# A change to a kernel

A Trainium2 kernel in raw Bass. Each change is traced through the code before it is run; then its result is given, and at the end why.

## The kernel

This version passes the check below. Parts that the changes do not touch are left out, as marked.

~~~python
from contextlib import ExitStack
import concourse.bass as bass
from concourse import mybir
P = 128
ALU = mybir.AluOpType
ACT = mybir.ActivationFunctionType
F32 = mybir.dt.float32
AX_X = mybir.AxisListType.X
LN_EPS = 1e-5
DEN_EPS = 1e-6
def build(nc, x, wq, bq, wk, bk, wv, bv, wc, we, wo, bo, gamma, beta, w_r, w_k, w_v, mu_r, mu_k, out):
    NB, S, D = x.shape
    NC = S // P
    KD = D // P
    G, HD = 4, 16
    KV = G * HD
    HALF = P // 2
    T = NB * P
    assert D == 256 and NB == 4 and KV == wk.shape[1] and NC % 2 == 0
    def chunk_at(dram, start):
        return dram.rearrange("b t d -> b (t d)")[:, bass.ds(start, P * D)].rearrange("b (t d) -> t b d", d=D)
    with ExitStack() as ctx:
        def sb(name, *shape):
            return ctx.enter_context(nc.sbuf_tensor(name, [P, *shape], F32))
        def sem(name):
            return ctx.enter_context(nc.semaphore(name))
        def bank(name):
            return ctx.enter_context(nc.psum_tensor(name, [P, 512], F32))
        ps_x = [bank("ps_x0"), bank("ps_x1")]
        ps_y = [bank("ps_y0"), bank("ps_y1")]
        ps_z = [bank("ps_z0"), bank("ps_z1")]
        ps_w = [bank("ps_w0"), bank("ps_w1")]
        ident = sb("ident", P)
        tri = sb("tri", P)
        causal = sb("causal", HALF)
        head_ones = sb("head_ones", 32)
        head_rep = sb("head_rep", 2 * NB, P)
        spread = sb("spread", 2, P)
        row_mask = sb("row_mask", 2)
        neg_half, ln_eps = sb("neg_half", NB), sb("ln_eps", NB)
        ones64, wait_carrier = sb("ones64", P), sb("wait_carrier", 1)
        wc_in, we_in, wk_in, wv_in = sb("wc_in", 64), sb("we_in", 64), sb("wk_in", KD, KV), sb("wv_in", KD, KV)
        bkv_col = sb("bkv_col", 2)
        ffn_in = [sb(f"ffn_in{i}", KD, D) for i in range(3)]
        wq_sb = sb("wq_sb", KD, 2, P)
        wo_sb = sb("wo_sb", 2, D)
        bq_col, neg_bq, bq_1 = sb("bq_col", 2), sb("neg_bq", 2), sb("bq_1", 2)
        gamma_bc, beta_bc, bo_bc = sb("gamma_bc", D), sb("beta_bc", D), sb("bo_bc", D)
        mu_r_col, mu_k_col = sb("mu_r_col", KD), sb("mu_k_col", KD)
        wcT, wkvT, cewe, bkv_lhs = sb("wcT", 64), sb("wkvT", 2, D), sb("cewe", KV), sb("bkv_lhs", 2, P)
        wkv_sb, bkv_bc = sb("wkv_sb", KD, 2 * KV), sb("bkv_bc", 2 * KV)
        wrT, wkT, wvT = sb("wrT", KD, D), sb("wkT", KD, D), sb("wvT", KD, D)
        x_in = [sb(f"x_in{i}", NB, D) for i in range(2)]
        a_tok = [sb(f"a_tok{i}", NB, D) for i in range(2)]
        xb_tok = [sb(f"xb_tok{i}", NB, D) for i in range(2)]
        stats0, mv0, rstd0 = sb("stats0", NB, 6), sb("mv0", NB, 2), sb("rstd0", NB)
        aT = sb("aT", KD, T)
        eq, qf = sb("eq", 2, T), [sb(f"qf{i}", 2, T) for i in range(2)]
        kb, ek = sb("kb", NB, KV), sb("ek", NB, KV)
        v_tok = sb("v_tok", NB, KV)
        v_pad = [sb(f"v_pad{i}", 2, NB, G, 2, HD) for i in range(2)]
        v_half = sb("v_half", NB, 2, KV)
        kf = sb("kf", NB * G, 2, HD)
        kfT = sb("kfT", 2, T)
        ksum, ksum_carry = sb("ksum", T), sb("ksum_carry", NB)
        prod = sb("prod", 2, T)
        denT, den, rden, rdenT, rden_bc = sb("denT", T), sb("den", NB, 16), sb("rden", NB, 16), sb("rdenT", T), sb("rden_bc", 2, T)
        dstate = sb("dstate", NB, 2, P)
        state = [sb(f"state{i}", NB, 2, P) for i in range(2)]
        probs = sb("probs", 2, 2, 512)
        oT = sb("oT", 2, NB, 2, HALF)
        y_tok, t_tok, x2_tok, z_tok = sb("y_tok", NB, D), sb("t_tok", NB, D), sb("x2_tok", NB, D), sb("z_tok", NB, D)
        stats1, mv1, rstd1 = sb("stats1", NB, 6), sb("mv1", NB, 2), sb("rstd1", NB)
# ... lines 74 to 82 left out
        s_st0, s_rs0, s_a, s_xb, s_ab = sem("stats0_done"), sem("rstd0_done"), sem("a_ready"), sem("xbeta_ready"), sem("abo_ready")
        s_aT_ps, s_aT = sem("aT_ps"), sem("aT_ready")
        s_q_ps, s_nq, s_eq, s_qf = sem("q_ps"), sem("negq"), sem("expq"), sem("qf_ready")
        s_kv_ps, s_kv, s_ek, s_ekm, s_kf = sem("kv_ps"), sem("kv_ready"), sem("expk"), sem("expk_min"), sem("kf_ready")
        s_kT_ps, s_kT, s_ks_ps, s_ks, s_carry = sem("kT_ps"), sem("kT_ready"), sem("ksum_ps"), sem("ksum_ready"), sem("carry_ready")
        s_dS_ps, s_dS, s_mid, s_next = sem("dstate_ps"), sem("dstate_ready"), sem("state_mid"), sem("state_next")
        s_prod, s_den_ps, s_denT, s_dtok_ps, s_den, s_rden = (
            sem("prod_ready"), sem("den_ps"), sem("denT_ready"), sem("dtok_ps"), sem("den_ready"), sem("rden_ready"))
        s_rT_ps, s_rT, s_rb_ps, s_rb = sem("rdenT_ps"), sem("rdenT_ready"), sem("rdenbc_ps"), sem("rdenbc_ready")
        s_sc, s_pr, s_o, s_oT = sem("scores_ps"), sem("probs_ready"), sem("o_ps"), sem("oT_ready")
        s_y_ps, s_y, s_st1, s_rs1, s_t, s_x2 = (
            sem("y_ps"), sem("y_ready"), sem("stats1_done"), sem("rstd1_done"), sem("t_ready"), sem("x2_ready"))
        s_st2, s_rs2, s_nb, s_z = sem("stats2_done"), sem("rstd2_done"), sem("nbias2_ready"), sem("z_ready")
        s_zT_ps, s_zcar, s_zT, s_dz, s_xk, s_xr = (
            sem("zT_ps"), sem("zshift_ready"), sem("zT_ready"), sem("dz_ready"), sem("xk_ready"), sem("xr_ready"))
        s_k_ps, s_rl, s_ka, s_r_ps, s_th, s_v_ps, s_gt, s_out = (
            sem("k_ps"), sem("relu_ready"), sem("kact_ready"), sem("r_ps"), sem("tanh_ready"), sem("v_ps"),
            sem("gated_ready"), sem("out_ready"))
        first = lambda c: isinstance(c, int) and c == 0
        def steps(eng, step, mix_only):
            step(0, 0, False, False)
            with eng.Fori(0, NC // 2 - 1) as pair:
                step(2 * pair + 1, 1, True, False)
                step(2 * pair + 2, 0, True, False)
            step(NC - 1, 1, True, True)
            mix_only(NC - 1, 1)
        block = ctx.enter_context(nc.Block())
        WEIGHT_DMAS = 0
        loads = [(wc_in[0:64, :], wc), (we_in[0:64, :], we),
                 (wk_in[:], wk.rearrange("(k p) n -> p k n", p=P)), (wv_in[:], wv.rearrange("(k p) n -> p k n", p=P)),
                 (bkv_col[0:64, 0:1], bk.rearrange("(n o) -> n o", o=1)),
# ... lines 114 to 128 left out
        WEIGHT_DMAS = len(loads)
# ... lines 130 to 132 left out
            def load(n, p):
                sp.dma_start(x_in[p][:], chunk_at(x, n * P * D)).then_inc(x_loaded[p], 16)
            def load_ahead(c, p):
                sp.wait_ge(s_xb, c + 1)
                sp.wait_ge(s_a, 4 * c + 4)
                load(c + 2, p)
            def store(m):
                sp.wait_ge(s_out, 2 * m + 3)
                sp.dma_start(chunk_at(out, m * P * D), out_tok[:]).then_inc(out_stored, 16)
# ... lines 142 to 156 left out
        def _(pool):
            links = [0]
            def link(ins):
                links[0] += 1
                ins.then_inc(pool_link, 1)
                pool.wait_ge(pool_link, links[0])
# ... lines 163 to 179 left out
            rep = head_rep[:].rearrange("p r (n d) -> p r n d", d=HD)
            link(nc.gpsimd.affine_select(out=rep, in_=rep, compare_op=ALU.is_ge, fill=0.0, base=0,
                                         pattern=[[0, 2 * NB], [-16, 8], [0, HD]], channel_multiplier=1))
            link(nc.gpsimd.affine_select(out=rep, in_=rep, compare_op=ALU.is_ge, fill=0.0, base=15,
                                         pattern=[[0, 2 * NB], [16, 8], [0, HD]], channel_multiplier=-1))
            link(nc.gpsimd.memset(spread[:], 0.0))
            spr = spread[0:16, :, :].rearrange("p a (n d) -> p a n d", d=HD)
            link(nc.gpsimd.affine_select(out=spr, in_=spr, compare_op=ALU.not_equal, fill=1.0, base=0,
                                         pattern=[[-8, 2], [-1, 8], [0, HD]], channel_multiplier=1))
            link(nc.gpsimd.memset(ln_eps[:], LN_EPS))
            nc.gpsimd.memset(out_tok[:, 0, 0:1], 0.0).then_inc(s_out, 1)
            nc.gpsimd.memset(neg_half[:], -0.5).then_inc(pool_const, 1)
            pool.wait_ge(pool_const, 1)
            def rstd(dst, mv, eps, stats_done, stats_value, done, value):
                pool.wait_ge(stats_done, stats_value)
                nc.gpsimd.tensor_tensor(dst[:], mv[:, :, 1], eps[:], ALU.add).then_inc(done, 1)
                pool.wait_ge(done, value)
                nc.gpsimd.tensor_tensor(dst[:], dst[:], neg_half[:], ALU.pow).then_inc(done, 1)
            def norm_x(n):
                rstd(rstd0, mv0, ln_eps, s_st0, 8 * n + 8, s_rs0, 2 * n + 1)
            def add_beta(n, p):
                if not isinstance(n, int) or n >= 2:
                    pool.wait_ge(s_x2, 4 * n - 4)
                nc.gpsimd.tensor_tensor(xb_tok[p][:], x_in[p][:], beta_bc[:].unsqueeze(1).to_broadcast([P, NB, D]),
                                        ALU.add).then_inc(s_xb, 1)
            def add_bo(c, p):
                pool.wait_ge(s_aT_ps, 2 * c + 2)
                nc.gpsimd.tensor_tensor(a_tok[p][:], a_tok[p][:], bo_bc[:].unsqueeze(1).to_broadcast([P, NB, D]),
                                        ALU.add).then_inc(s_ab, 1)
            def mix_norms(m):
                rstd(rstd1, mv1, ln_eps, s_st1, 8 * m + 8, s_rs1, 2 * m + 1)
                rstd(rstd2, mv2, ln_eps, s_st2, 8 * m + 8, s_rs2, 2 * m + 1)
            def finish(m):
                pool.wait_ge(out_stored, 16 * m + 16)
                for i in range(2):
                    pool.wait_ge(s_gt, 2 * m + i + 2)
                    nc.gpsimd.tensor_tensor(out_tok[:, 2 * i:2 * i + 2, :],
                                            gated[:, i].rearrange("p (b d) -> p b d", b=2),
                                            x2_tok[:, 2 * i:2 * i + 2, :], ALU.add).then_inc(s_out, 1)
            def states(n, p):
                pool.wait_ge(s_dS, n + 1)
                if not first(n):
                    pool.wait_ge(s_next, n)
                nc.gpsimd.tensor_tensor(state[p][:, :, 1, :], state[p][:, :, 0, :], dstate[:, :, 0, :],
                                        ALU.add).then_inc(s_mid, 1)
                nc.gpsimd.tensor_tensor(state[1 - p][:, :, 0, :], state[p][:, :, 0, :], dstate[:, :, 1, :],
                                        ALU.add).then_inc(s_next, 1)
            def step(c, p, mix, last):
                if not last:
                    norm_x(c + 1)
                if mix:
                    mix_norms(c - 1)
                if not last:
                    add_bo(c + 1, 1 - p)
                    add_beta(c + 1, 1 - p)
                    states(c + 1, 1 - p)
                if mix:
                    finish(c - 1)
            def mix_only(m, p):
                mix_norms(m)
                finish(m)
            pool.wait_ge(weights_in, 16 * WEIGHT_DMAS)
            pool.wait_ge(dve_const, 1)
            norm_x(0)
            add_bo(0, 0)
            add_beta(0, 0)
            states(0, 0)
            steps(pool, step, mix_only)
        @block.tensor
        def _(pe):
            mm, tr = nc.tensor.matmul, nc.tensor.transpose
# ... lines 251 to 261 left out
            pe.wait_ge(prep_sb, 1)
            mm(ps_x[1][0:64, 128:128 + KV], wcT[0:64, :], we_in[0:64, :], start=True, stop=True).then_inc(prep_ps, 1)
            pe.wait_ge(prep_sb, 2)
            pe.wait_ge(bias_lhs, 1)
# ... lines 266 to 268 left out
                       cewe[0:64, :], start=True, stop=True)
            for i in range(2):
                last = mm(ps_y[1][:, 256 + i * KV:256 + (i + 1) * KV], bkv_lhs[0:64, i, :], cewe[0:64, :],
                          start=True, stop=True)
            last.then_inc(prep_ps, 1)
            pe.wait_ge(prep_sb, 3)
            def transpose_a(n, p):
                pe.wait_ge(s_a, 4 * n + 4)
                for k in range(KD):
                    for b in range(NB):
                        last = tr(ps_x[k][:, b * P:(b + 1) * P], a_tok[p][:, b, k * P:(k + 1) * P], ident[:])
                    last.then_inc(s_aT_ps, 1)
            def queries(n):
                pe.wait_ge(s_aT, 2 * n + 2)
                for a in range(2):
                    for k in range(KD):
                        last = mm(ps_x[a][:, :], wq_sb[:, k, a, :], aT[:, k, :], start=(k == 0), stop=(k == KD - 1))
                    last.then_inc(s_q_ps, 1)
            def keys_values(n):
                pe.wait_ge(s_qf, 2 * n + 2)
                for b in range(NB):
                    for k in range(KD):
                        last = mm(ps_x[0][:, b * P:(b + 1) * P], aT[:, k, b * P:(b + 1) * P], wkv_sb[:, k, :],
                                  start=(k == 0), stop=(k == KD - 1))
                last.then_inc(s_kv_ps, 1)
            def out_projection(m):
                pe.wait_ge(s_oT, 2 * m + 2)
                pe.wait_ge(s_gt, 2 * m + 1)
                for b in range(NB):
                    for a in range(2):
                        last = mm(ps_w[b // 2][:, (b % 2) * D:(b % 2 + 1) * D], oT[:, a, b, :, :], wo_sb[:, a, :],
                                  start=(a == 0), stop=(a == 1))
                    if b % 2:
                        last.then_inc(s_y_ps, 1)
            def key_sums(n):
                pe.wait_ge(s_kf, 2 * n + 2)
                if not first(n):
                    pe.wait_ge(s_rb, 2 * n)
                for b in range(NB):
                    last = tr(ps_x[0][:, b * P:(b + 1) * P], kf[:, b * G:(b + 1) * G, :, :], ident[:])
                last.then_inc(s_kT_ps, 1)
                for b in range(NB):
                    last = mm(ps_x[1][:, b * P:(b + 1) * P], kf[:, b * G:(b + 1) * G, :, :], tri[:], start=True, stop=True)
                last.then_inc(s_ks_ps, 1)
                pe.wait_ge(s_kv, 5 * n + 5)
                if not first(n):
                    pe.wait_ge(s_pr, 8 * n)
                for b in range(NB):
                    last = mm(ps_z[1][:, b * P:(b + 1) * P], kf[:, b * G:(b + 1) * G, :, :], v_half[:, b, :, :],
                              start=True, stop=True)
                last.then_inc(s_dS_ps, 1)
            def scores(c, p, b):
                if b == 0:
                    pe.wait_ge(s_kT, 2 * c + 2)
                    pe.wait_ge(s_mid, c + 1)
                    if not first(c):
                        pe.wait_ge(s_oT, 2 * c)
                else:
                    pe.wait_ge(s_pr, 8 * c + 2 * b)
                for pair in range(2):
                    if pair:
                        from_state(c, p, b, 0)
                        pe.wait_ge(s_sc, 16 * c + 4 * b + 2)
                    for g in (2 * pair, 2 * pair + 1):
                        for j in range(2):
                            for u in range(2):
                                rows, t0 = slice(32 * g, 32 * g + 32), b * P + HALF * u
                                col = (pair * 2 + j) * P
                                last = mm(ps_z[g % 2][HALF * u:HALF * u + HALF, col:col + P], kfT[rows, j, t0:t0 + HALF],
                                          qf[p][rows, :, t0:t0 + HALF], start=True, stop=True, skip_group_check=True)
                        last.then_inc(s_sc, 1)
            def from_state(c, p, b, u):
                t0 = b * P + HALF * u
                mm(ps_y[u][:, b * P:(b + 1) * P], state[p][:, b, u, :], qf[p][:, :, t0:t0 + HALF], start=(b == 0),
                   stop=False, skip_group_check=True)
            def outputs(c, p, b):
                pe.wait_ge(s_pr, 8 * c + 2 * b + 2)
                from_state(c, p, b, 1)
                cols = slice(b * P, (b + 1) * P)
                for j in range(2):
                    for u in range(2):
                        rows = slice(HALF * u, HALF * u + HALF)
                        for g in range(G):
                            col = (g // 2 * 2 + j) * P
                            last = mm(ps_y[u][32 * g:32 * g + 32, cols], v_pad[p][rows, j, b, g, :, :],
                                      probs[rows, b % 2, g % 2, col:col + P], start=False, stop=(j == 1),
                                      skip_group_check=True)
                last.then_inc(s_o, 1)
            def denominators(c):
                pe.wait_ge(s_prod, c + 1)
                if not first(c):
                    pe.wait_ge(s_y, 2 * c)
                for a in range(2):
                    last = mm(ps_w[0][32 * a:32 * a + 32, :], head_ones[:], prod[:, a, :], start=True, stop=True)
                last.then_inc(s_den_ps, 1)
            def denominators_by_token(c):
                pe.wait_ge(s_denT, c + 1)
                for b in range(NB):
                    last = tr(ps_w[1][:, b * P:(b + 1) * P], denT[:, b * P:(b + 1) * P], ident[:])
                last.then_inc(s_dtok_ps, 1)
            def reciprocals(c, mix):
                if mix:
                    pe.wait_ge(s_zT, 2 * c)
                pe.wait_ge(s_rden, c + 1)
                for b in range(NB):
                    last = tr(ps_w[0][0:16, b * P:(b + 1) * P], rden[:, b, :], ident[:])
                last.then_inc(s_rT_ps, 1)
            def spread_reciprocals(c, last_chunk):
                if not last_chunk:
                    pe.wait_ge(s_kv, 5 * c + 7)
                pe.wait_ge(s_rT, c + 1)
                for a in range(2):
                    mm(ps_x[a][:, :], spread[0:16, a, :], rdenT[0:16, :], start=True, stop=True).then_inc(s_rb_ps, 1)
            def transpose_z(m, c):
                pe.wait_ge(s_z, 4 * m + 4)
                if c is not None:
                    pe.wait_ge(s_den, c + 1)
                for k in range(KD):
                    for b in range(NB):
                        last = tr(ps_w[k][:, b * P:(b + 1) * P], z_tok[:, b, k * P:(k + 1) * P], ident[:])
                    last.then_inc(s_zT_ps, 1)
            def mix_k(m, c):
                pe.wait_ge(s_xk, 2 * m + 2)
                if c is not None:
                    pe.wait_ge(s_rT, c + 1)
                for n in range(2):
                    for k in range(KD):
                        last = mm(ps_w[n][:, :], wkT[:, k, n * P:(n + 1) * P], xk[:, k, :, :], start=(k == 0),
                                  stop=(k == KD - 1))
                    last.then_inc(s_k_ps, 1)
            def mix_r(m, c):
                pe.wait_ge(s_xr, 2 * m + 2)
                if c is None:
                    pe.wait_ge(s_rb, 2 * m + 2)
                    pe.wait_ge(s_th, 2 * m)
                elif c == NC - 1 if isinstance(c, int) else False:
                    pe.wait_ge(s_rb, 2 * c + 2)
                else:
                    pe.wait_ge(s_ks, 4 * c + 8)
                for b in range(NB):
                    for k in range(KD):
                        last = mm(ps_x[b // 2][:, (b % 2) * D:(b % 2 + 1) * D], xr[:, k, b, :], wrT[:, k, :],
                                  start=(k == 0), stop=(k == KD - 1))
                    if b % 2:
                        last.then_inc(s_r_ps, 1)
            def mix_v(m):
                pe.wait_ge(s_ka, 2 * m + 2)
                for b in range(NB):
                    for k in range(KD):
                        last = mm(ps_w[b // 2][:, (b % 2) * D:(b % 2 + 1) * D], k_act[:, k, b * P:(b + 1) * P],
                                  wvT[:, k, :], start=(k == 0), stop=(k == KD - 1))
                    if b % 2:
                        last.then_inc(s_v_ps, 1)
            def step(c, p, mix, last):
                scores(c, p, 0)
                if mix:
                    out_projection(c - 1)
                scores(c, p, 1)
                outputs(c, p, 0)
                if not last:
                    transpose_a(c + 1, 1 - p)
                denominators(c)
                scores(c, p, 2)
                outputs(c, p, 1)
                if not last:
                    queries(c + 1)
                denominators_by_token(c)
                scores(c, p, 3)
                outputs(c, p, 2)
                if mix:
                    transpose_z(c - 1, c)
                if not last:
                    keys_values(c + 1)
                reciprocals(c, mix)
                outputs(c, p, 3)
                spread_reciprocals(c, last)
                if not last:
                    key_sums(c + 1)
                if mix:
                    mix_k(c - 1, c)
                    mix_r(c - 1, c)
                    mix_v(c - 1)
            def mix_only(m, p):
                out_projection(m)
                transpose_z(m, None)
                mix_k(m, None)
                mix_r(m, None)
                mix_v(m)
            transpose_a(0, 0)
            queries(0)
            keys_values(0)
            key_sums(0)
            steps(pe, step, mix_only)
        @block.scalar
        def _(act):
            def copy(dst, src, **kw):
                return nc.scalar.activation(dst, src, ACT.Copy, **kw)
            act.wait_ge(prep_ps, 1)
            copy(wcT[0:64, :], ps_x[1][0:64, 0:64])
            copy(wkvT[0:64, :, :].rearrange("p i n -> p (i n)"), ps_x[0][0:64, :]).then_inc(prep_sb, 1)
            act.wait_ge(prep_ps, 2)
            copy(cewe[0:64, :], ps_x[1][0:64, 128:128 + KV]).then_inc(prep_sb, 1)
            copy(wrT[:].rearrange("p k n -> p (k n)"), ps_w[0][:, :])
            copy(wkT[:].rearrange("p k n -> p (k n)"), ps_w[1][:, :])
            copy(wvT[:].rearrange("p k n -> p (k n)"), ps_y[0][:, :], scale=0.5)
            act.wait_ge(prep_ps, 3)
            copy(wkv_sb[:].rearrange("p k n -> p (k n)"), ps_y[1][:, 0:256])
            copy(bkv_bc[:], ps_y[1][:, 256:384]).then_inc(prep_sb, 1)
            def a_out(n):
                for k in range(KD):
                    act.wait_ge(s_aT_ps, 2 * n + k + 1)
                    copy(aT[:, k, :], ps_x[k][:, :]).then_inc(s_aT, 1)
            def queries(n):
                for a in range(2):
                    act.wait_ge(s_q_ps, 2 * n + a + 1)
                    nc.scalar.activation(eq[:, a, :], ps_x[a][:, :], ACT.Relu, bias=neg_bq[:, a:a + 1],
                                         scale=-1.0).then_inc(s_nq, 1)
                for a in range(2):
                    act.wait_ge(s_nq, 2 * n + a + 1)
                    nc.scalar.activation(eq[:, a, :], eq[:, a, :], ACT.Exp, scale=-1.0).then_inc(s_eq, 1)
            def keys(n):
                act.wait_ge(s_kv, 5 * n + 1)
                nc.scalar.activation(ek[:], kb[:], ACT.Exp).then_inc(s_ek, 1)
            def key_sums(n):
                act.wait_ge(s_kT_ps, n + 1)
                for j in range(2):
                    copy(kfT[:, j, :], ps_x[0][:, :], scale=row_mask[:, j:j + 1]).then_inc(s_kT, 1)
                act.wait_ge(s_ks_ps, n + 1)
                if not first(n):
                    act.wait_ge(s_carry, n)
                for b in range(NB):
                    nc.scalar.activation(ksum[:, b * P:(b + 1) * P], ps_x[1][:, b * P:(b + 1) * P], ACT.Identity,
                                         bias=ksum_carry[:, b:b + 1]).then_inc(s_ks, 1)
                act.wait_ge(s_ks, 4 * n + 4)
                copy(ksum_carry[:], ksum[:].rearrange("p (b t) -> p b t", b=NB)[:, :, P - 1]).then_inc(s_carry, 1)
            def step(c, p, mix, last):
                if not last:
                    a_out(c + 1)
                act.wait_ge(s_den_ps, c + 1)
                copy(denT[0:64, :], ps_w[0][0:64, :]).then_inc(s_denT, 1)
                if not last:
                    queries(c + 1)
                if mix:
                    normalise_z(c - 1)
                    shift_z(c - 1)
                if not last:
                    keys(c + 1)
                act.wait_ge(s_rT_ps, c + 1)
                copy(rdenT[0:16, :], ps_w[0][0:16, :]).then_inc(s_rT, 1)
                for a in range(2):
                    act.wait_ge(s_rb_ps, 2 * c + a + 1)
                    copy(rden_bc[:, a, :], ps_x[a][:, :]).then_inc(s_rb, 1)
                if not last:
                    key_sums(c + 1)
                if mix:
                    channel(c - 1)
# ... lines 525 to 530 left out
            def shift_z(m):
                copy(zT[:, :, :, 0], zT[:, :, :, P]).then_inc(s_zcar, 1)
                act.wait_ge(s_zcar, m + 1)
                if not first(m):
                    act.wait_ge(s_xr, 2 * m)
                for k in range(KD):
                    act.wait_ge(s_zT_ps, 2 * m + k + 1)
                    copy(zT[:, k, :, 1:P + 1], ps_w[k][:, :].rearrange("p (b t) -> p b t", b=NB)).then_inc(s_zT, 1)
            def channel(m):
                for n in range(2):
# ... lines 541 to 545 left out
            def mix_only(m, p):
                normalise_z(m)
                shift_z(m)
                channel(m)
# ... lines 550 to 556 left out
        def _(dve):
            V = nc.vector
            for t in (*v_pad, v_half, zT, ksum_carry, state[0], denT):
                V.memset(t[:], 0.0)
            V.memset(ones64[:], 1.0).then_inc(s_gt, 1)
            dve.wait_ge(pool_const, 1)
            dve.wait_ge(weights_in, 16 * WEIGHT_DMAS)
            for j in range(2):
                V.tensor_reduce(row_mask[:, j:j + 1], head_ones[:, j:8:2], AX_X, ALU.add)
            V.tensor_scalar(neg_bq[:], bq_col[:], -1.0, None, ALU.mult)
            V.tensor_scalar(bq_1[:], bq_col[:], 1.0, None, ALU.add).then_inc(dve_const, 1)
            dve.wait_ge(dve_const, 1)
            for i in range(2):
                last = V.tensor_scalar(bkv_lhs[0:64, i, :], ones64[0:64, :], bkv_col[0:64, i:i + 1], None, ALU.mult)
            last.then_inc(bias_lhs, 1)
            def row_stats(src, stats, mv, done, c):
                for b in range(NB):
                    V.bn_stats(stats[:, b, :], src[:, b, :]).then_inc(done, 1)
                dve.wait_ge(done, 8 * c + NB)
                V.memset(wait_carrier[:], 0.0)
                for b in range(NB):
                    V.bn_aggr(mv[:, b, :], stats[:, b, :]).then_inc(done, 1)
            def norm_x(c, p):
                dve.wait_ge(x_loaded[p], 8 * c + (16 if p == 0 else 8))
                row_stats(x_in[p], stats0, mv0, s_st0, c)
            def norm_x_scale(c, p):
                dve.wait_ge(s_st0, 8 * c + 8)
                dve.wait_ge(s_rs0, 2 * c + 2)
                for b in range(NB):
                    V.tensor_scalar(a_tok[p][:, b, :], x_in[p][:, b, :], mv0[:, b, 0:1], rstd0[:, b:b + 1], ALU.subtract,
                                    ALU.mult).then_inc(s_a, 1)
            def keys_values(n, p):
                dve.wait_ge(s_kv_ps, n + 1)
                kv = ps_x[0][:, :].rearrange("p (b n) -> p b n", b=NB)
                bias = bkv_bc[:].unsqueeze(1).to_broadcast([P, NB, 2 * KV])
                V.tensor_tensor(kb[:], kv[:, :, 0:KV], bias[:, :, 0:KV], ALU.add).then_inc(s_kv, 1)
                V.tensor_tensor(v_tok[:], kv[:, :, KV:2 * KV], bias[:, :, KV:2 * KV], ALU.add).then_inc(s_kv, 1)
                dve.wait_ge(s_kv, 5 * n + 2)
                V.tensor_copy(v_half[:, :, 1, :], v_tok[:])
                V.tensor_copy(v_half[0:HALF, :, 0, :], v_tok[0:HALF]).then_inc(s_kv, 1)
                for j in range(2):
                    V.tensor_copy(v_pad[p][:, j, :, :, j, :].rearrange("p b g d -> p (b g) d"),
                                  v_tok[:].rearrange("p b (g d) -> p (b g) d", d=HD)).then_inc(s_kv, 1)
                dve.wait_ge(s_ek, n + 1)
                V.tensor_scalar(ek[:], ek[:], 1.0, None, ALU.min).then_inc(s_ekm, 1)
                dve.wait_ge(s_ekm, n + 1)
                for j in range(2):
                    V.scalar_tensor_tensor(out=kf[:, :, j, :], in0=kb[:].rearrange("p b (g d) -> p (b g) d", d=HD),
                                           scalar=1.0, in1=ek[:].rearrange("p b (g d) -> p (b g) d", d=HD),
                                           op0=ALU.add, op1=ALU.max).then_inc(s_kf, 1)
            def queries(n, p):
                for a in range(2):
                    dve.wait_ge(s_eq, 2 * n + a + 1)
                    V.scalar_tensor_tensor(out=qf[p][:, a, :], in0=ps_x[a][:, :], scalar=bq_1[:, a:a + 1],
                                           in1=eq[:, a, :], op0=ALU.add, op1=ALU.max).then_inc(s_qf, 1)
            def add_residual(m, p):
                dve.wait_ge(s_ab, m + 1)
                for i in range(2):
                    dve.wait_ge(s_y_ps, 2 * m + i + 1)
                    V.tensor_tensor(y_tok[:, 2 * i:2 * i + 2, :], ps_w[i][:, :].rearrange("p (b d) -> p b d", b=2),
                                    a_tok[p][:, 2 * i:2 * i + 2, :], ALU.add).then_inc(s_y, 1)
                dve.wait_ge(s_y, 2 * m + 2)
                row_stats(y_tok, stats1, mv1, s_st1, m)
            def state_increment(c):
                dve.wait_ge(s_dS_ps, c + 1)
                if not first(c):
                    dve.wait_ge(s_next, c)
                V.tensor_tensor(dstate[:].rearrange("p b u (g j d) -> p (b u g) j d", g=G, j=2),
                                ps_z[1][:, :].rearrange("p (r d) -> p r d", d=HD).unsqueeze(2).to_broadcast([P, 32, 2, HD]),
                                head_rep[:].rearrange("p r (g j d) -> p (r g) j d", g=G, j=2),
                                ALU.mult).then_inc(s_dS, 1)
            def denominator_terms(c, p):
                dve.wait_ge(s_ks, 4 * c + 4)
                dve.wait_ge(s_qf, 2 * c + 2)
                V.tensor_tensor(prod[:], qf[p][:], ksum[:].unsqueeze(1).to_broadcast([P, 2, T]), ALU.mult).then_inc(s_prod, 1)
            def mask(c, b):
                if not (first(c) and b < 2):
                    dve.wait_ge(s_o, 4 * c + b - 1)
                for z in range(2):
                    dve.wait_ge(s_sc, 16 * c + 4 * b + z + 3)
                    V.tensor_tensor(probs[:, b % 2, z, :].rearrange("p (r s) -> p r s", s=HALF),
                                    ps_z[z][:, :].rearrange("p (r s) -> p r s", s=HALF),
                                    causal[:].unsqueeze(1).to_broadcast([P, 8, HALF]), ALU.mult).then_inc(s_pr, 1)
            def second_residual(m, p):
                dve.wait_ge(s_st1, 8 * m + 8)
                for b in range(NB):
                    V.scalar_tensor_tensor(out=t_tok[:, b, :], in0=y_tok[:, b, :], scalar=mv1[:, b, 0:1], in1=gamma_bc[:],
                                           op0=ALU.subtract, op1=ALU.mult).then_inc(s_t, 1)
                dve.wait_ge(s_rs1, 2 * m + 2)
                dve.wait_ge(s_xb, m + 1)
                dve.wait_ge(s_out, 2 * m + 1)
                for b in range(NB):
                    dve.wait_ge(s_t, 4 * m + b + 1)
                    V.scalar_tensor_tensor(out=x2_tok[:, b, :], in0=t_tok[:, b, :], scalar=rstd1[:, b:b + 1],
                                           in1=xb_tok[p][:, b, :], op0=ALU.mult, op1=ALU.add).then_inc(s_x2, 1)
            def second_stats(m):
                dve.wait_ge(s_x2, 4 * m + 4)
                row_stats(x2_tok, stats2, mv2, s_st2, m)
            def second_bias(m):
                dve.wait_ge(s_st2, 8 * m + 8)
                dve.wait_ge(s_rs2, 2 * m + 2)
                V.scalar_tensor_tensor(out=nbias2[:], in0=mv2[:, :, 0], scalar=-1.0, in1=rstd2[:], op0=ALU.mult,
                                       op1=ALU.mult).then_inc(s_nb, 1)
            def reciprocal(c):
                dve.wait_ge(s_dtok_ps, c + 1)
                V.tensor_scalar(den[:].rearrange("p b (a n) -> p b a n", a=2),
                                ps_w[1][:, :].rearrange("p (b a n) -> p b a n", b=NB, a=4)[:, :, 0:2, 0:8],
                                DEN_EPS, None, ALU.add).then_inc(s_den, 1)
                dve.wait_ge(s_den, c + 1)
                V.reciprocal(rden[:], den[:]).then_inc(s_rden, 1)
            def divide(c):
                dve.wait_ge(s_o, 4 * c + 4)
                dve.wait_ge(s_rb, 2 * c + 2)
                for u in range(2):
                    V.tensor_tensor(oT[:, :, :, u, :], ps_y[u][:, :].rearrange("p (b a s) -> p a b s", b=NB, a=2),
                                    rden_bc[:].rearrange("p a (b u s) -> p a b u s", b=NB, u=2)[:, :, :, u, :],
                                    ALU.mult).then_inc(s_oT, 1)
            def token_difference(m):
                dve.wait_ge(s_zT, 2 * m + 2)
                now, before = zT[:, :, :, 1:P + 1], zT[:, :, :, 0:P]
                V.tensor_tensor(dz[:], now.rearrange("p k b t -> p (k b) t"), before.rearrange("p k b t -> p (k b) t"),
                                ALU.subtract).then_inc(s_dz, 1)
            def token_shift(m):
                dve.wait_ge(s_dz, m + 1)
                for dst, mu, done in ((xk, mu_k_col, s_xk), (xr, mu_r_col, s_xr)):
                    for k in range(KD):
                        V.scalar_tensor_tensor(out=dst[:, k], in0=dz[:, k * NB:(k + 1) * NB, :], scalar=mu[:, k:k + 1],
                                               in1=zT[:, k, :, 0:P], op0=ALU.mult, op1=ALU.add).then_inc(done, 1)
            def square_k(m):
                for i in range(2):
                    dve.wait_ge(s_rl, 2 * m + i + 1)
                    V.tensor_tensor(k_act[:, i], relu_k[:, i], relu_k[:, i], ALU.mult).then_inc(s_ka, 1)
            def gate(m):
                for i in range(2):
                    dve.wait_ge(s_th, 2 * m + i + 1)
                    dve.wait_ge(s_v_ps, 2 * m + i + 1)
                    V.scalar_tensor_tensor(out=gated[:, i, :], in0=tanh_r[:, i, :], scalar=1.0, in1=ps_w[i][:, :],
                                           op0=ALU.add, op1=ALU.mult).then_inc(s_gt, 1)
            def step(c, p, mix, last):
                denominator_terms(c, p)
                mask(c, 0)
                if not last:
                    norm_x(c + 1, 1 - p)
                if mix:
                    add_residual(c - 1, 1 - p)
                if not last:
                    norm_x_scale(c + 1, 1 - p)
                mask(c, 1)
                if mix:
                    second_residual(c - 1, 1 - p)
                    second_stats(c - 1)
                mask(c, 2)
                if mix:
                    second_bias(c - 1)
                reciprocal(c)
                if not last:
                    queries(c + 1, 1 - p)
                mask(c, 3)
                if mix:
                    token_difference(c - 1)
                if not last:
                    keys_values(c + 1, 1 - p)
                if mix:
                    token_shift(c - 1)
                divide(c)
                if not last:
                    state_increment(c + 1)
                if mix:
                    square_k(c - 1)
                    gate(c - 1)
            def mix_only(m, p):
                add_residual(m, p)
                second_residual(m, p)
                second_stats(m)
                second_bias(m)
                token_difference(m)
                token_shift(m)
                square_k(m)
                gate(m)
            norm_x(0, 0)
            norm_x_scale(0, 0)
            dve.wait_ge(prep_sb, 3)
            queries(0, 0)
            keys_values(0, 0)
            state_increment(0)
            steps(dve, step, mix_only)
_INS = ['L0_attn_x', 'L0_attn_Wq', 'L0_attn_bq', 'L0_attn_Wk', 'L0_attn_bk', 'L0_attn_Wv', 'L0_attn_bv', 'L0_attn_Wc',
        'L0_attn_We', 'L0_attn_Wo', 'L0_attn_bo', 'L0_attn_gamma', 'L0_attn_beta', 'L0_ffn_W_r', 'L0_ffn_W_k',
        'L0_ffn_W_v', 'L0_ffn_mu_r', 'L0_ffn_mu_k']
def kernel(**inputs):
# ... lines 747 to 752 left out
    for name in _INS:
        a = _np.ascontiguousarray(inputs[name])
        arrays[f"in_{name}_dram"] = a
        args.append(nc.dram_tensor(f"in_{name}_dram", a.shape, _mybir.dt.from_np(a.dtype), kind="ExternalInput").ap())
    args.append(nc.dram_tensor("out_dram", inputs['L0_attn_x'].shape, _mybir.dt.float32, kind="ExternalOutput").ap())
# ... lines 758 to 761 left out
~~~

## The check

Each version is built for the chip and then run in the instruction-level simulator with its race detector on. The run must end, and the outputs must be finite and agree with the reference within bounds. A version can fail by a data race, a semaphore race, a deadlock, NaN or inf, wrong values, a read of memory that it has not written, or a refusal by the build. The simulator fills memory that was never written with NaN and refuses most reads of bytes that still belong to an earlier tile. The race detector takes semaphore waits and drains, with what follows from them, as order. Queue order serves between TensorE's matmuls and transposes, except in the row-tile case below; on another engine it does not order a compute instruction's write after an earlier compute instruction's read, whatever the distance. It also counts as data races, when nothing orders them, two engines on one PSUM bank and 32-partition quadrant, reads included; two matmuls from different row tiles of one tiling mode into one bank and quadrant; and two Pool instructions in which different Q7 cores both read or both write the same 16 partitions, the cores being counted from each operand's start partition. A wait on an engine's compute instruction covers its earlier compute instructions. Most reads of SBUF or PSUM bytes last written under another tensor's name are refused, padding included.

## Change 1, to the kernel above

~~~diff
--- before.py
+++ after.py
@@ -5,6 +5,7 @@
 ALU = mybir.AluOpType
 ACT = mybir.ActivationFunctionType
 F32 = mybir.dt.float32
+F32R = mybir.dt.float32r
 AX_X = mybir.AxisListType.X
 LN_EPS = 1e-5
 DEN_EPS = 1e-6
@@ -36,6 +37,7 @@
         head_ones = sb("head_ones", 32)
         head_rep = sb("head_rep", 2 * NB, P)
         spread = sb("spread", 2, P)
+        spread_r = ctx.enter_context(nc.sbuf_tensor("spread_r", [P, 2, P], F32R))
         row_mask = sb("row_mask", 2)
         neg_half, ln_eps = sb("neg_half", NB), sb("ln_eps", NB)
         ones64, wait_carrier = sb("ones64", P), sb("wait_carrier", 1)
@@ -51,7 +53,8 @@
         wkv_sb, bkv_bc = sb("wkv_sb", KD, 2 * KV), sb("bkv_bc", 2 * KV)
         wrT, wkT, wvT = sb("wrT", KD, D), sb("wkT", KD, D), sb("wvT", KD, D)
         x_in = [sb(f"x_in{i}", NB, D) for i in range(2)]
-        a_tok = [sb(f"a_tok{i}", NB, D) for i in range(2)]
+        a_tok = sb("a_tok", NB, D)
+        abo_tok = [sb(f"abo_tok{i}", NB, D) for i in range(2)]
         xb_tok = [sb(f"xb_tok{i}", NB, D) for i in range(2)]
         stats0, mv0, rstd0 = sb("stats0", NB, 6), sb("mv0", NB, 2), sb("rstd0", NB)
         aT = sb("aT", KD, T)
@@ -64,7 +67,8 @@
         kfT = sb("kfT", 2, T)
         ksum, ksum_carry = sb("ksum", T), sb("ksum_carry", NB)
         prod = sb("prod", 2, T)
-        denT, den, rden, rdenT, rden_bc = sb("denT", T), sb("den", NB, 16), sb("rden", NB, 16), sb("rdenT", T), sb("rden_bc", 2, T)
+        denT, den, rden, rdenT, rden_bc = sb("denT", T), sb("den", NB, 16), sb("rden", NB, 16), ctx.enter_context(nc.sbuf_tensor("rdenT", [P, T], F32R)), sb("rden_bc", 2, T)
+        rden_parts = sb("rden_parts", NB, 2, 16)
         dstate = sb("dstate", NB, 2, P)
         state = [sb(f"state{i}", NB, 2, P) for i in range(2)]
         probs = sb("probs", 2, 2, 512)
@@ -88,6 +92,7 @@
         s_dS_ps, s_dS, s_mid, s_next = sem("dstate_ps"), sem("dstate_ready"), sem("state_mid"), sem("state_next")
         s_prod, s_den_ps, s_denT, s_dtok_ps, s_den, s_rden = (
             sem("prod_ready"), sem("den_ps"), sem("denT_ready"), sem("dtok_ps"), sem("den_ready"), sem("rden_ready"))
+        s_rparts = sem("rden_high_ready")
         s_rT_ps, s_rT, s_rb_ps, s_rb = sem("rdenT_ps"), sem("rdenT_ready"), sem("rdenbc_ps"), sem("rdenbc_ready")
         s_sc, s_pr, s_o, s_oT = sem("scores_ps"), sem("probs_ready"), sem("o_ps"), sem("oT_ready")
         s_y_ps, s_y, s_st1, s_rs1, s_t, s_x2 = (
@@ -99,11 +104,14 @@
             sem("k_ps"), sem("relu_ready"), sem("kact_ready"), sem("r_ps"), sem("tanh_ready"), sem("v_ps"),
             sem("gated_ready"), sem("out_ready"))
         first = lambda c: isinstance(c, int) and c == 0
+        within = lambda c: not isinstance(c, int) or c < NC
         def steps(eng, step, mix_only):
             step(0, 0, False, False)
-            with eng.Fori(0, NC // 2 - 1) as pair:
-                step(2 * pair + 1, 1, True, False)
+            step(1, 1, True, False)
+            with eng.Fori(0, NC // 2 - 2) as pair:
                 step(2 * pair + 2, 0, True, False)
+                step(2 * pair + 3, 1, True, False)
+            step(NC - 2, 0, True, False)
             step(NC - 1, 1, True, True)
             mix_only(NC - 1, 1)
         block = ctx.enter_context(nc.Block())
@@ -183,9 +191,10 @@
             link(nc.gpsimd.affine_select(out=rep, in_=rep, compare_op=ALU.is_ge, fill=0.0, base=15,
                                          pattern=[[0, 2 * NB], [16, 8], [0, HD]], channel_multiplier=-1))
             link(nc.gpsimd.memset(spread[:], 0.0))
-            spr = spread[0:16, :, :].rearrange("p a (n d) -> p a n d", d=HD)
-            link(nc.gpsimd.affine_select(out=spr, in_=spr, compare_op=ALU.not_equal, fill=1.0, base=0,
-                                         pattern=[[-8, 2], [-1, 8], [0, HD]], channel_multiplier=1))
+            spr = spread[0:32, :, :].rearrange("p a (n d) -> p a n d", d=HD)
+            for part in range(2):
+                link(nc.gpsimd.affine_select(out=spr, in_=spr, compare_op=ALU.not_equal, fill=1.0, base=-16 * part,
+                                             pattern=[[-8, 2], [-1, 8], [0, HD]], channel_multiplier=1))
             link(nc.gpsimd.memset(ln_eps[:], LN_EPS))
             nc.gpsimd.memset(out_tok[:, 0, 0:1], 0.0).then_inc(s_out, 1)
             nc.gpsimd.memset(neg_half[:], -0.5).then_inc(pool_const, 1)
@@ -203,8 +212,10 @@
                 nc.gpsimd.tensor_tensor(xb_tok[p][:], x_in[p][:], beta_bc[:].unsqueeze(1).to_broadcast([P, NB, D]),
                                         ALU.add).then_inc(s_xb, 1)
             def add_bo(c, p):
-                pool.wait_ge(s_aT_ps, 2 * c + 2)
-                nc.gpsimd.tensor_tensor(a_tok[p][:], a_tok[p][:], bo_bc[:].unsqueeze(1).to_broadcast([P, NB, D]),
+                pool.wait_ge(s_a, 4 * c + 4)
+                if not isinstance(c, int) or c >= 2:
+                    pool.wait_ge(s_y, 2 * c - 2)
+                nc.gpsimd.tensor_tensor(abo_tok[p][:], a_tok[:], bo_bc[:].unsqueeze(1).to_broadcast([P, NB, D]),
                                         ALU.add).then_inc(s_ab, 1)
             def mix_norms(m):
                 rstd(rstd1, mv1, ln_eps, s_st1, 8 * m + 8, s_rs1, 2 * m + 1)
@@ -225,14 +236,14 @@
                 nc.gpsimd.tensor_tensor(state[1 - p][:, :, 0, :], state[p][:, :, 0, :], dstate[:, :, 1, :],
                                         ALU.add).then_inc(s_next, 1)
             def step(c, p, mix, last):
-                if not last:
-                    norm_x(c + 1)
                 if mix:
                     mix_norms(c - 1)
                 if not last:
                     add_bo(c + 1, 1 - p)
                     add_beta(c + 1, 1 - p)
                     states(c + 1, 1 - p)
+                if within(c + 2):
+                    norm_x(c + 2)
                 if mix:
                     finish(c - 1)
             def mix_only(m, p):
@@ -241,6 +252,7 @@
             pool.wait_ge(weights_in, 16 * WEIGHT_DMAS)
             pool.wait_ge(dve_const, 1)
             norm_x(0)
+            norm_x(1)
             add_bo(0, 0)
             add_beta(0, 0)
             states(0, 0)
@@ -272,18 +284,20 @@
                           start=True, stop=True)
             last.then_inc(prep_ps, 1)
             pe.wait_ge(prep_sb, 3)
-            def transpose_a(n, p):
+            def transpose_a(n):
                 pe.wait_ge(s_a, 4 * n + 4)
+                if not first(n):
+                    pe.wait_ge(s_ks, 4 * n)
                 for k in range(KD):
                     for b in range(NB):
-                        last = tr(ps_x[k][:, b * P:(b + 1) * P], a_tok[p][:, b, k * P:(k + 1) * P], ident[:])
+                        last = tr(ps_x[k][:, b * P:(b + 1) * P], a_tok[:, b, k * P:(k + 1) * P], ident[:])
                     last.then_inc(s_aT_ps, 1)
-            def queries(n):
-                pe.wait_ge(s_aT, 2 * n + 2)
-                for a in range(2):
-                    for k in range(KD):
-                        last = mm(ps_x[a][:, :], wq_sb[:, k, a, :], aT[:, k, :], start=(k == 0), stop=(k == KD - 1))
-                    last.then_inc(s_q_ps, 1)
+            def queries(n, a):
+                if a == 0:
+                    pe.wait_ge(s_aT, 2 * n + 2)
+                for k in range(KD):
+                    last = mm(ps_x[a][:, :], wq_sb[:, k, a, :], aT[:, k, :], start=(k == 0), stop=(k == KD - 1))
+                last.then_inc(s_q_ps, 1)
             def keys_values(n):
                 pe.wait_ge(s_qf, 2 * n + 2)
                 for b in range(NB):
@@ -291,15 +305,15 @@
                         last = mm(ps_x[0][:, b * P:(b + 1) * P], aT[:, k, b * P:(b + 1) * P], wkv_sb[:, k, :],
                                   start=(k == 0), stop=(k == KD - 1))
                 last.then_inc(s_kv_ps, 1)
-            def out_projection(m):
-                pe.wait_ge(s_oT, 2 * m + 2)
+            def out_projection(m, i):
+                if i == 0:
+                    pe.wait_ge(s_oT, 2 * m + 2)
                 pe.wait_ge(s_gt, 2 * m + 1)
-                for b in range(NB):
+                for b in (2 * i, 2 * i + 1):
                     for a in range(2):
-                        last = mm(ps_w[b // 2][:, (b % 2) * D:(b % 2 + 1) * D], oT[:, a, b, :, :], wo_sb[:, a, :],
+                        last = mm(ps_w[i][:, (b % 2) * D:(b % 2 + 1) * D], oT[:, a, b, :, :], wo_sb[:, a, :],
                                   start=(a == 0), stop=(a == 1))
-                    if b % 2:
-                        last.then_inc(s_y_ps, 1)
+                last.then_inc(s_y_ps, 1)
             def key_sums(n):
                 pe.wait_ge(s_kf, 2 * n + 2)
                 if not first(n):
@@ -371,14 +385,14 @@
                     pe.wait_ge(s_zT, 2 * c)
                 pe.wait_ge(s_rden, c + 1)
                 for b in range(NB):
-                    last = tr(ps_w[0][0:16, b * P:(b + 1) * P], rden[:, b, :], ident[:])
+                    last = tr(ps_w[0][0:32, b * P:(b + 1) * P], rden_parts[:, b, :, :], ident[:])
                 last.then_inc(s_rT_ps, 1)
             def spread_reciprocals(c, last_chunk):
                 if not last_chunk:
                     pe.wait_ge(s_kv, 5 * c + 7)
                 pe.wait_ge(s_rT, c + 1)
                 for a in range(2):
-                    mm(ps_x[a][:, :], spread[0:16, a, :], rdenT[0:16, :], start=True, stop=True).then_inc(s_rb_ps, 1)
+                    mm(ps_x[a][:, :], spread_r[0:32, a, :], rdenT[0:32, :], start=True, stop=True).then_inc(s_rb_ps, 1)
             def transpose_z(m, c):
                 pe.wait_ge(s_z, 4 * m + 4)
                 if c is not None:
@@ -422,21 +436,25 @@
             def step(c, p, mix, last):
                 scores(c, p, 0)
                 if mix:
-                    out_projection(c - 1)
+                    out_projection(c - 1, 0)
+                if not last:
+                    transpose_a(c + 1)
                 scores(c, p, 1)
+                if mix:
+                    out_projection(c - 1, 1)
                 outputs(c, p, 0)
-                if not last:
-                    transpose_a(c + 1, 1 - p)
                 denominators(c)
                 scores(c, p, 2)
+                if not last:
+                    queries(c + 1, 0)
                 outputs(c, p, 1)
                 if not last:
-                    queries(c + 1)
+                    queries(c + 1, 1)
                 denominators_by_token(c)
                 scores(c, p, 3)
+                if mix:
+                    transpose_z(c - 1, c)
                 outputs(c, p, 2)
-                if mix:
-                    transpose_z(c - 1, c)
                 if not last:
                     keys_values(c + 1)
                 reciprocals(c, mix)
@@ -449,13 +467,15 @@
                     mix_r(c - 1, c)
                     mix_v(c - 1)
             def mix_only(m, p):
-                out_projection(m)
+                out_projection(m, 0)
+                out_projection(m, 1)
                 transpose_z(m, None)
                 mix_k(m, None)
                 mix_r(m, None)
                 mix_v(m)
-            transpose_a(0, 0)
-            queries(0)
+            transpose_a(0)
+            queries(0, 0)
+            queries(0, 1)
             keys_values(0)
             key_sums(0)
             steps(pe, step, mix_only)
@@ -514,7 +534,7 @@
                 if not last:
                     keys(c + 1)
                 act.wait_ge(s_rT_ps, c + 1)
-                copy(rdenT[0:16, :], ps_w[0][0:16, :]).then_inc(s_rT, 1)
+                copy(rdenT[0:32, :], ps_w[0][0:32, :]).then_inc(s_rT, 1)
                 for a in range(2):
                     act.wait_ge(s_rb_ps, 2 * c + a + 1)
                     copy(rden_bc[:, a, :], ps_x[a][:, :]).then_inc(s_rb, 1)
@@ -564,6 +584,7 @@
             for j in range(2):
                 V.tensor_reduce(row_mask[:, j:j + 1], head_ones[:, j:8:2], AX_X, ALU.add)
             V.tensor_scalar(neg_bq[:], bq_col[:], -1.0, None, ALU.mult)
+            V.tensor_copy(spread_r[0:32], spread[0:32])
             V.tensor_scalar(bq_1[:], bq_col[:], 1.0, None, ALU.add).then_inc(dve_const, 1)
             dve.wait_ge(dve_const, 1)
             for i in range(2):
@@ -582,8 +603,11 @@
             def norm_x_scale(c, p):
                 dve.wait_ge(s_st0, 8 * c + 8)
                 dve.wait_ge(s_rs0, 2 * c + 2)
-                for b in range(NB):
-                    V.tensor_scalar(a_tok[p][:, b, :], x_in[p][:, b, :], mv0[:, b, 0:1], rstd0[:, b:b + 1], ALU.subtract,
+                if not first(c):
+                    dve.wait_ge(s_aT_ps, 2 * c)
+                    dve.wait_ge(s_ab, c)
+                for b in range(NB):
+                    V.tensor_scalar(a_tok[:, b, :], x_in[p][:, b, :], mv0[:, b, 0:1], rstd0[:, b:b + 1], ALU.subtract,
                                     ALU.mult).then_inc(s_a, 1)
             def keys_values(n, p):
                 dve.wait_ge(s_kv_ps, n + 1)
@@ -614,7 +638,7 @@
                 for i in range(2):
                     dve.wait_ge(s_y_ps, 2 * m + i + 1)
                     V.tensor_tensor(y_tok[:, 2 * i:2 * i + 2, :], ps_w[i][:, :].rearrange("p (b d) -> p b d", b=2),
-                                    a_tok[p][:, 2 * i:2 * i + 2, :], ALU.add).then_inc(s_y, 1)
+                                    abo_tok[p][:, 2 * i:2 * i + 2, :], ALU.add).then_inc(s_y, 1)
                 dve.wait_ge(s_y, 2 * m + 2)
                 row_stats(y_tok, stats1, mv1, s_st1, m)
             def state_increment(c):
@@ -663,7 +687,11 @@
                                 ps_w[1][:, :].rearrange("p (b a n) -> p b a n", b=NB, a=4)[:, :, 0:2, 0:8],
                                 DEN_EPS, None, ALU.add).then_inc(s_den, 1)
                 dve.wait_ge(s_den, c + 1)
-                V.reciprocal(rden[:], den[:]).then_inc(s_rden, 1)
+                V.reciprocal(rden[:], den[:]).then_inc(s_rparts, 1)
+                dve.wait_ge(s_rparts, 2 * c + 1)
+                V.tensor_copy(rden_parts[:, :, 0, :].bitcast(F32R), rden[:]).then_inc(s_rparts, 1)
+                dve.wait_ge(s_rparts, 2 * c + 2)
+                V.tensor_tensor(rden_parts[:, :, 1, :], rden[:], rden_parts[:, :, 0, :], ALU.subtract).then_inc(s_rden, 1)
             def divide(c):
                 dve.wait_ge(s_o, 4 * c + 4)
                 dve.wait_ge(s_rb, 2 * c + 2)
@@ -695,12 +723,8 @@
             def step(c, p, mix, last):
                 denominator_terms(c, p)
                 mask(c, 0)
-                if not last:
-                    norm_x(c + 1, 1 - p)
                 if mix:
                     add_residual(c - 1, 1 - p)
-                if not last:
-                    norm_x_scale(c + 1, 1 - p)
                 mask(c, 1)
                 if mix:
                     second_residual(c - 1, 1 - p)
@@ -721,8 +745,13 @@
                 divide(c)
                 if not last:
                     state_increment(c + 1)
+                if within(c + 2):
+                    norm_x(c + 2, p)
                 if mix:
                     square_k(c - 1)
+                if within(c + 2):
+                    norm_x_scale(c + 2, p)
+                if mix:
                     gate(c - 1)
             def mix_only(m, p):
                 add_residual(m, p)
@@ -736,7 +765,9 @@
             norm_x(0, 0)
             norm_x_scale(0, 0)
             dve.wait_ge(prep_sb, 3)
+            norm_x(1, 1)
             queries(0, 0)
+            norm_x_scale(1, 1)
             keys_values(0, 0)
             state_increment(0)
             steps(dve, step, mix_only)
~~~

### Trace

1. The hunks in order.
- `F32R`; new `spread_r` [P,2,P].
- `a_tok` becomes one buffer; new `abo_tok[2]`.
- `rdenT` becomes F32R; new `rden_parts` [P,4,2,16]; new semaphore `s_rparts`.
- `within`; `steps` peels chunks 1 and NC-2.
- `spread` is filled on 32 rows.
- Pool: `add_bo` waits on `s_a` and `s_y`; `norm_x` moves to chunk c+2.
- PE: `transpose_a` moves earlier with an `s_ks` wait; `queries` and `out_projection` split; `transpose_z` goes before `outputs(c, p, 2)`; the reciprocal matmuls use 32 rows.
- ACT: the `rdenT` copy takes 32 rows.
- DVE: copy to `spread_r`, rounded and residual parts, and norm two chunks ahead.

2. Loop shape. With NC=8 the steps are 0, 1, then `Fori(0, 2)` giving 2,3 and 4,5, then 6, 7. Each chunk occurs once and parity matches. `within(c + 2)` is true for symbolic c; the largest is NC-3, which names NC-1. For integer NC-2 and NC-1 it is false. Norms cover 0, 1, then 2..NC-1. S is not printed, so NC of at least 6 is taken; the other constants fit it.

3. Does the single `a_tok` get overwritten early? Scaling chunk n waits `s_aT_ps >= 2n` and `s_ab >= n`. Transposes of n-1 bring `s_aT_ps` to 2n, and `add_bo(n-1)` brings `s_ab` to n. For n=1 these are 2 and 1; for n=5, 10 and 5. Both readers are done. `add_bo(n)` waits `s_a >= 4n+4`, all four writes. Closed.

4. Is `abo_tok[p]` rewritten under its reader? Chunk n replaces n-2. The wait `s_y >= 2n-2` is exactly both increments of `add_residual(n-2)`. Chunk 2 waits for 2. `add_residual(m, p)` waits `s_ab >= m+1` before reading. Closed.

5. `mv0`, `stats0`, `rstd0` are still single. `norm_x(n+1)` on DVE follows `norm_x_scale(n)`, which waited `s_st0 >= 8n+8` and `s_rs0 >= 2n+2`, so Pool's read of `mv0` and the `stats0` reads are over. The DVE scale reads of `mv0` precede `bn_aggr` through `dve.wait_ge(done, 8 * c + NB)`, since those stats instructions come after the scales. Pool rewrites `rstd0` only after `s_st0 >= 8(n+1)+8`, which covers the scales of n. `x_loaded` waits: chunk 1 needs 16, chunk 2 needs 32, chunk 3 needs 32, all matching.

6. `transpose_a(c + 1)` writes both `ps_x` banks early. Last users: the key sums of c, and for c at least 2 `mix_r(c-2)`, read by the ACT tanh.
- `s_ks >= 4(c+1)` covers ACT's reads of the key sums, and the preceding `kfT` copies from bank 0.
- `out_projection(c - 1, 0)` waited `s_gt >= 2c-1`. With the initial increment, `gate(c-2)` ends at 2c-1, and `gate` waits `s_th >= 2(c-2)+2`. At c=4 this is 7 and 6. Closed.
- At c=0 no `mix_r` has run; at c=1 `step(0)` had none.

7. Split queries: half 0 waits `s_aT >= 2n+2`, so ACT has copied both banks; half 1 inherits this. ACT's relu on bank 0 meets PE only on bank 1.

8. Split projection: from c=2 on, `ps_w[i]` was last read by `gate(c-2)` and `s_gt` covers both banks. DVE reads bank 0 while PE writes bank 1. `denominators(c)` waits `s_y >= 2c`, both residual reads.

9. `transpose_z` earlier: `ps_w[1]` is freed by `s_den >= c+1`, `ps_w[0]` by the `s_denT` wait in `denominators_by_token`. Does it starve DVE? `s_den` comes from `reciprocal(c)` before `mask(c, 3)`; `s_z` needs `second_bias`, also earlier. `mask(c, 3)` waits `s_o >= 4c+2`, given by `outputs(c, p, 1)`, before the moved block. No cycle in printed lines; normalise_z is partly hidden.

10. Startup. DVE: norm 0, scale 0, `prep_sb` 3, norm 1, queries 0, then scale 1 waiting `s_ab >= 1`. Pool: rstd 0, rstd 1, then `add_bo(0)` needing `s_a >= 4`, already given. PE's `transpose_a(0)` needs the same. Closed.

11. Steady state. DVE runs `state_increment(c+1)`, `norm_x(c+2)`, `square_k`, `norm_x_scale(c+2)`, `gate(c-1)`. Pool runs `states(c+1)`, rstd of c+2, `finish(c-1)`. Scale needs `s_aT_ps >= 2c+4`, from early in PE step c, whose `s_a` came in DVE step c-1, and `s_ab >= c+2`, which needs only `s_y >= 2c`. No circle among compute engines.

12. Does the load of c+2 arrive? `load_ahead(c, p)` waits `s_xb >= c+1` and `s_a >= 4c+4`, both from before step c. A store of c-1 ahead of it on SP would close a circle: `s_out` needs `finish(c-1)`, which needs `gate(c-1)`, now behind `norm_x(c+2)`. The SP call order is left out and is not guessed at. The printed waits allow the load; this is the chief residual risk.

13. Reciprocal parts. `s_rparts` rises by two per chunk; waits 2c+1 and 2c+2 order reciprocal, rounded copy and residual. The prior chunk's `rden` and `rden_parts` reads precede `s_rden`, PE's transpose, `s_rT` and `s_rb`, which `divide` waits on. The residual is small, so rounding it to F32R loses little.

14. Rows: `base=0` puts ones where p=8a+n, `base=-16` where p=16+8a+n, matching [part, 16]. PE, ACT and matmul all use 32 rows, all written. `spread_r` is copied after `pool_const`, and reaches PE before use through `dve_const`, `bias_lhs` and later waits. Both matmul operands are F32R and written as F32R by DVE and ACT. The Trainium skill does not say more of float32r matmul operands. `rden_parts` goes through an fp32 transpose.

15. Space. Printed tensors come to about 150,000 bytes per partition before the change, hidden ones near 37,000; growth is 4096+1024+512. That is well under the roughly 208 KiB of the SBUF page.

16. Weighing: no fault follows from the printed lines. The riskiest new access is `transpose_a` into `ps_x`, closed by `pe.wait_ge(s_ks, 4 * n)` with the earlier `s_gt` wait. A deadlock through the unseen SP order is the alternative. The forecast is a pass, with that reserve.

Verdict before the run: it passes the check (chance of passing: 66 in 100).

### Result

The version passed the check.

## Why change 1 passed

A near version failed with a data race:

~~~text
PsumBankConflict: PSUM bank conflict (core 0): PE WRITE(ps_x1) and the earlier Activation READ(ps_x1) both use PSUM bank 1, partitions 0-31, and nothing orders them: the earlier instruction is Activation instruction #21 and engine PE is only synchronized with Activation instructions through #17.
Prior Instruction I-2147 : ACT Activation out=[dt.float32@ksum_set+384:[[512, 128], [1, 128]]] in=[dt.float32@ps_x1_set+384:[[512, 128], [1, 128]], dt.float32@ksum_carry_set+3:[[4, 128], [1, 1]], 1, 0] func=ActivationFunctionType.Identity  update:S[ksum_ready]++1
[cut]
~~~

From that version to this one:

~~~diff
--- before.py
+++ after.py
@@ -287,4 +287,6 @@
             def transpose_a(n):
                 pe.wait_ge(s_a, 4 * n + 4)
+                if not first(n):
+                    pe.wait_ge(s_ks, 4 * n)
                 for k in range(KD):
                     for b in range(NB):
~~~

Most fragile is the new place of `transpose_a(c + 1)`: it writes `ps_x[0]` and `ps_x[1]` right after `out_projection(c - 1, 0)`, or right after `scores(c, p, 0)` when c=0. ACT may still be reading `ps_x[1]` into `ksum`. Of the waits PE has made there, `s_kT >= 2 * c + 2` covers only the two `kfT` copies. From c=2 on, the `s_gt` wait of `out_projection(c - 1, 0)` reaches ACT through `gate(c-2)` and its `s_th` wait, likely signalled in `channel(c-2)`, which follows `key_sums(c)` on ACT. The open cases are then c=0 and c=1. The new `pe.wait_ge(s_ks, 4 * n)` with n=c+1 asks for all four `ksum` activations of chunk c.

The near version lacks only that wait. Its message pairs a PE write of `ps_x1` with ACT #21, which reads `ps_x1_set+384` with `ksum_carry_set+3`: the b=3 activation. PE had followed ACT only through #17, likely the second `kfT` copy, four instructions earlier. The PE write is likely chunk 1's transpose, where the wait is `s_ks >= 4`.

The original kernel transposed after `outputs(c, p, 0)`, whose `s_pr >= 8 * c + 2` wait follows `mask(c, 0)`. On DVE that mask follows `denominator_terms(c)`, which waits `s_ks >= 4 * c + 4`. Moving the transposes lost this indirect cover.

The deciding rule is that two engines on one PSUM bank and 32-partition quadrant must be ordered, reads included. The message reports it, and the PSUM page gives it as `PSUM_COLLISION` on trn2. On a chip: not run.

The trace in hindsight. The forecast was right. Step 6 decided it, naming the key-sum reads and the `s_ks` wait. Step 11 is false in "needs only `s_y >= 2c`": `add_bo(c + 1)` also waits `s_a >= 4c+8`, and on Pool it stands behind `mix_norms(c - 1)`. Both come from work ahead of the scaling of c+2, so its conclusion stands. Step 12 left the SP call order open; the pass settles that no circle arises in the simulator. Step 9 rested partly on the hidden `normalise_z`, step 15 on an estimate of hidden tensors, and step 2 on an unprinted S. The pass also clears the build and value doubts about the F32R operands, in the simulator only.

To carry over. When PE writes to a PSUM bank are moved earlier past a wait, list every reader of that bank and check that a remaining or added wait covers the last one, since the old cover may have come indirectly through another engine's queue.
